# A change to a kernel

A Trainium2 kernel in Tile. Each change is traced through the code before it is run; then its result is given, and at the end why.

## The kernel

This version passes the check below. Parts that the changes do not touch are left out, as marked.

~~~python
from contextlib import ExitStack
import concourse.bass as bass
import concourse.tile as tile
from concourse import mybir
from concourse._compat import with_exitstack
from concourse.masks import make_identity
F32 = mybir.dt.float32
I32 = mybir.dt.int32
AF = mybir.ActivationFunctionType
ALU = mybir.AluOpType
AX = mybir.AxisListType
PSUM = bass.MemoryType.PSUM
DRAM = bass.MemoryType.DRAM
P = 128
H = W = 64
HW = H * W
HP = WP = H + 2
TAPS = 9
CH = 512
NCH = HW // CH
NE = 4
TOPK = 2
GN_EPS = 1e-5
BN_EPS = 1e-5
REACH = 2.0
SW = 8
NS = W // SW
NB = HW // NS // P
# ... lines 29 to 45 left out
NQ = HP * WP // P
TQ = 4
MARGIN = WP + 1
@with_exitstack
def deform_moe_conv(
# ... lines 51 to 62 left out
    expert_w: bass.AP,
    expert_b: bass.AP,
    shared_w: bass.AP,
# ... lines 66 to 70 left out
):
    nc = tc.nc
    B = x.shape[0]
    const = ctx.enter_context(tc.tile_pool(name="const", bufs=1))
    small = ctx.enter_context(tc.tile_pool(name="small", bufs=2))
    ydram = ctx.enter_context(tc.tile_pool(name="ydram", bufs=1, space=DRAM))
    gsel = const.tile([P, 32, 4], F32, name="gsel")
# ... lines 78 to 85 left out
    )
    gsel = gsel.rearrange("p a b -> p (a b)")
    nhalf = const.tile([P, 1], F32, name="nhalf")
    nc.gpsimd.memset(nhalf, -0.5)
    ident = const.tile([P, P], F32, name="ident")
    make_identity(nc, ident)
    db_sb = const.tile([P, 1], F32, name="db_sb")
    gamma_sb = const.tile([P, 1], F32, name="gamma_sb")
    beta_sb = const.tile([P, 1], F32, name="beta_sb")
    offb_sb = const.tile([P, 1], F32, name="offb_sb")
    lower = const.tile([P, NE, NE], F32, name="lower")
    nc.gpsimd.memset(lower, 1.0)
    nc.gpsimd.affine_select(
        out=lower, in_=lower, compare_op=ALU.is_gt, fill=0.0, base=0,
        pattern=[[1, NE], [-1, NE]], channel_multiplier=0,
    )
    gw_sb = const.tile([P, NE], F32, name="gw_sb")
    gb_sb = const.tile([P, NE], F32, name="gb_sb")
# ... lines 104 to 123 stand in the diff
        nc.vector.tensor_tensor(d, mv[:, 0:1], pm[:, 0:1], ALU.subtract)
        e = small.tile([P, 1], F32, name="e")
        nc.vector.scalar_tensor_tensor(e, d, d, mv[:, 1:2], ALU.mult, ALU.add)
        yield
        pv = ps.tile([P, CH], F32, name="pv", tag=tag)
        nc.tensor.matmul(pv[:, 0:1], lhsT=gsel, rhs=e, start=True, stop=True)
        gm = small.tile([P, 1], F32, name="gm")
        nc.vector.tensor_tensor(gm, mv[:, 0:1], d, ALU.subtract)
        scale = small.tile([P, 1], F32, name="scale")
        rsqrt(scale, pv[:, 0:1], GN_EPS)
        yield
        shift = small.tile([P, 1], F32, name="shift")
        nc.vector.scalar_tensor_tensor(shift, gm, -1.0, scale, ALU.mult, ALU.mult)
        pooled = small.tile([P, 1], F32, name="pooled")
        nc.vector.tensor_tensor(pooled, d, scale, ALU.mult)
        made.extend((scale, shift, pooled, gm))
    def idle(n):
        for _ in range(n):
            yield
    def padded(pool, name):
        t = pool.tile([P, HP, WP], F32, name=name)
        nc.vector.memset(t[:, 0, :], 0.0)
        nc.vector.memset(t[:, HP - 1, :], 0.0)
        nc.vector.memset(t[:, 1 : HP - 1, 0:1], 0.0)
        nc.vector.memset(t[:, 1 : HP - 1, WP - 1 : WP], 0.0)
        return t
    def by_windows():
        with ExitStack() as st:
            a1 = st.enter_context(tc.tile_pool(name="a1", bufs=1))
            a2 = st.enter_context(tc.tile_pool(name="a2", bufs=2))
            a3 = st.enter_context(tc.tile_pool(name="a3", bufs=3))
            a4 = st.enter_context(tc.tile_pool(name="a4", bufs=2))
            a5 = st.enter_context(tc.tile_pool(name="a5", bufs=2))
            a6 = st.enter_context(tc.tile_pool(name="a6", bufs=1))
            dram = st.enter_context(tc.tile_pool(name="dram", bufs=1, space=DRAM))
            ps_a = st.enter_context(tc.tile_pool(name="ps_a", bufs=2, space=PSUM))
            ps_o = st.enter_context(tc.tile_pool(name="ps_o", bufs=1, space=PSUM))
            ps_v = st.enter_context(tc.tile_pool(name="ps_v", bufs=3, space=PSUM))
            ps_y = st.enter_context(tc.tile_pool(name="ps_y", bufs=1, space=PSUM))
            st.enter_context(tc.manual_schedule())
            offw_sb = a6.tile([P, TAPS, 32], F32, name="offw_sb")
            dw_sb = a6.tile([P, TAPS, P], F32, name="dw_sb")
            base = a6.tile([P, 32], F32, name="base")
            grid = a6.tile([P, HAT], F32, name="grid")
            xs = a1.tile([P, HP, W], F32, name="xs")
            part = lambda c: xs[:, 1 + 8 * c : 9 + 8 * c, :].rearrange("p h w -> p (h w)")
            warm = const.tile([P, 1], F32, name="warm")
            nc.scalar.activation(warm, nhalf, AF.Sigmoid)
            for c in range(NCH):
# ... lines 173 to 207 left out
            def load(b, engine, n):
                for c in range(0, NCH, n):
                    engine.dma_start(
                        out=xs[:, 1 + 8 * c : 1 + 8 * (c + n), :].rearrange("p h w -> p (h w)"),
                        in_=x[b, :, c * CH : (c + n) * CH],
                    )
                    yield
            def positions(b, h):
                if h == 0:
                    made[b] = (
                        a2.tile([P, 2, NB, 4, 32], F32, name="om"),
                        a2.tile([P, NS, TAPS, NB], F32, name="msk"),
                    )
                return made[b]
            def transform(h, vt, *engines):
                e1, e2, e0, e3 = engines
                n = W // 4
                c0 = W // 2 * h
                even = lambda a, m: xs[:, :, c0 + a : c0 + a + 2 * m - 1 : 2]
                odd = lambda a, m: xs[:, :, c0 + a + 1 : c0 + a + 2 * m : 2]
                e1.tensor_tensor(vt[:, 1], even(0, n), odd(0, n), ALU.add)
                e2.tensor_tensor(vt[:, 2], odd(0, n), even(0, n), ALU.subtract)
                yield
                if h == 0:
                    e0.tensor_tensor(
                        vt[:, 0, :, 1:], odd(0, n - 1), odd(2, n - 1), ALU.subtract
                    )
                    e0.tensor_scalar(vt[:, 0, :, 0:1], odd(0, 1), -1.0, None, ALU.mult)
                    e3.tensor_tensor(vt[:, 3], even(0, n), even(2, n), ALU.subtract)
                else:
                    e0.tensor_tensor(vt[:, 0], odd(-2, n), odd(0, n), ALU.subtract)
                    e3.tensor_tensor(
                        vt[:, 3, :, : n - 1], even(0, n - 1), even(2, n - 1), ALU.subtract
                    )
                    e0.tensor_copy(vt[:, 3, :, n - 1 : n], even(2 * n - 2, 1))
# ... lines 243 to 256 left out
            def offsets(pc):
                half = a1.tile([P, H, SW // 2], F32, name="ohalf")
# ... lines 259 to 271 left out
            def turn(oc):
                po = ps_a.tile([P, NB, 4, 32], F32, name="po", tag="aux")
# ... lines 274 to 279 left out
            def reaches(b, h, flat):
                nc.vector.tensor_reduce(
                    reach[:, 2 * b + h : 2 * b + h + 1], flat[:, :, 0:18], AX.XY, ALU.max,
                    apply_absolute_value=True,
                )
            def place(b, h, flat):
                nc.vector.tensor_tensor(
                    made[b][0][:, h].rearrange("p a b c -> p (a b) c"), flat,
                    base.unsqueeze(1).to_broadcast([P, 4 * NB, 32]), ALU.add,
                )
            def mask(b, h):
                om, msk = made[b]
# ... lines 292 to 295 left out
            def table(b, engine, ps, tag):
                v = tables[b % 2].rearrange("(x r) (y c) -> r x y c", r=2, c=P)
                pairs = HP // 2
                for j0 in range(0, pairs, 4):
                    n = min(4, pairs - j0)
                    px = ps.tile([P, 4, P], F32, name="px", tag=tag)
                    for i in range(n):
                        r = 2 * (j0 + i)
                        nc.tensor.transpose(
                            px[:, i, :],
                            xs[:, r : r + 2, :].rearrange("p h w -> p (h w)"), ident,
                        )
                    tq = a2.tile([P, 4, P], F32, name="tq", bufs=5)
                    nc.scalar.copy(tq[:, :n, :], px[:, :n, :])
                    for r in range(2):
                        engine.dma_start(
                            out=v[r, 3 : 3 + W, 1 + j0 : 1 + j0 + n, :],
                            in_=tq[r * W : (r + 1) * W, :n, :],
                        )
                    yield
                tabled.add(b)
            def prepare(b):
                pace = 1 if b == 1 else 2
                stats = small.tile([P, NCH, 6], F32, name="stats")
                for c in range(NCH):
                    nc.vector.bn_stats(stats[:, c, :], part(c))
# ... lines 322 to 328 stand in the diff
                for c in range(NCH):
                    nc.scalar.activation(
                        part(c), part(c), AF.Identity, bias=shift, scale=scale
                    )
                    yield
                def half(h):
                    positions(b, h)
                    vt = a1.tile([P, 4, HP, W // 4], F32, name="vt")
                    yield from transform(h, vt, nc.vector, nc.gpsimd, nc.vector, nc.gpsimd)
                    if h == 1 and b + 1 < B:
                        loading.append(later(b + 1))
                    yield from idle(3)
                    got = []
                    for _ in convolve(vt, got):
                        yield from idle(pace)
                    for oc in offsets(*got):
                        yield
                    yield from idle(3)
                    flat = turn(oc)
                    reaches(b, h, flat)
                    place(b, h, flat)
                    yield
                    mask(b, h)
                    yield
                yield from half(0)
                yield from idle(2)
                for _ in table(b, nc.gpsimd, ps_a, "aux"):
                    yield from idle(pace)
                yield from half(1)
            def later(b):
                yield from idle(6)
                yield from load(b, nc.gpsimd, 2)
            def begin(coming):
                stats = small.tile([P, NCH, 6], F32, name="stats")
# ... lines 363 to 369 stand in the diff
                        nc.scalar.activation(
                            part(c), part(c), AF.Identity, bias=shift, scale=scale
                        )
                    else:
                        nc.vector.tensor_scalar(
                            part(c), part(c), scale, shift, ALU.mult, ALU.add
                        )
                positions(0, 0)
                tabling = table(0, nc.sync, ps_v, "pv")
                for _ in range(4):
                    next(tabling)
                vt = a1.tile([P, 4, HP, W // 4], F32, name="vt")
                run(transform(0, vt, nc.vector, nc.vector, nc.vector, nc.gpsimd))
                got = []
                for _ in convolve(vt, got):
                    for _ in range(2):
                        next(tabling, None)
                n = 4 * HP * W // 4
                vt = a5.tile([P, TAPS, CH], F32, name="val").rearrange("p k n -> p (k n)")
                vt = vt[:, :n].rearrange("p (k r t) -> p k r t", k=4, r=HP)
                run(transform(1, vt, nc.vector, nc.vector, nc.vector, nc.vector))
                run(load(1, nc.gpsimd, 2))
                wins[0] = windows(0)
                for oc in offsets(*got):
                    pass
# ... lines 395 to 398 left out
                next(hatting)
                mask(0, 0)
                for _ in range(2):
                    next(coming)
                run(hatting)
                smats[0] = matrix()
                room = a5.tile([P, TAPS, CH], F32, name="val").rearrange("p k n -> p (k n)")
# ... lines 406 to 408 left out
                room = a1.tile([P, 4, HP, W // 4], F32, name="vt")
                room = room.rearrange("p k r t -> p (k r t)")
                tps = [a3.tile([P, NSP], F32, name="tp") for _ in range(NQC - 1)]
# ... lines 412 to 418 left out
                got = []
# ... lines 420 to 449 left out
            def windows(i):
# ... lines 451 to 453 left out
                for h in range(2):
                    n = WIN // 2
                    src = bass.AP(
# ... lines 457 to 534 left out
            made = {}
# ... lines 536 to 553 left out
            def run(steps):
                for _ in steps:
                    pass
# ... lines 557 to 564 left out
            coming = rest()
# ... lines 566 to 594 left out
                            py = ps_y.tile([P, CH], F32, name="py")
# ... lines 596 to 609 left out
    def by_gathering():
        with ExitStack() as st:
            a1 = st.enter_context(tc.tile_pool(name="f1", bufs=1))
            a2 = st.enter_context(tc.tile_pool(name="f2", bufs=2))
# ... lines 614 to 617 left out
            ps_x = st.enter_context(tc.tile_pool(name="fx", bufs=1, space=PSUM))
            ps_t = st.enter_context(tc.tile_pool(name="ft", bufs=2, space=PSUM))
            ps_y = st.enter_context(tc.tile_pool(name="fy", bufs=2, space=PSUM))
            offw_sb = a1.tile([P, TAPS, 32], F32, name="foffw_sb")
            nc.sync.dma_start(out=offw_sb, in_=off_w)
            dw_sb = a1.tile([P, TAPS, P], F32, name="fdw_sb")
            nc.sync.dma_start(out=dw_sb, in_=dw)
            pad = padded(a1, "fpad")
            base = a1.tile([P, NT, 27], F32, name="fbase")
            gi = a1.tile([P, NT, 3, 3], I32, name="gi", tag="fl_i")
            bb = a1.tile([P, 27], F32, name="bb")
            nc.sync.dma_start(out=bb, in_=off_row.partition_broadcast(P))
            for half in range(2):
                rows = slice(64 * half, 64 * half + 64)
                nc.gpsimd.iota(
                    gi[rows], pattern=[[2, NT], [1, 3], [0, 3]], base=half - 1,
# ... lines 634 to 636 left out
            gj = a1.tile([P, NT, 3, 3], I32, name="gj", tag="fl_i")
            for half in range(2):
                rows = slice(64 * half, 64 * half + 64)
                nc.gpsimd.iota(
                    gj[rows], pattern=[[0, NT], [0, 3], [1, 3]], base=-1, channel_multiplier=1
# ... lines 642 to 644 left out
            nc.vector.tensor_tensor(
                base, base, bb.unsqueeze(1).to_broadcast([P, NT, 27]), ALU.add
            )
            table = dram.tile([MARGIN + HP * WP, 4 * P], F32, name="ftable")
            v = table.rearrange("r (s c) -> r s c", c=P)
            stat_d = dram.tile([B, P, NCH * 6], F32, name="stat_d")
            rest = HP * WP - NQ * P
            zeros = a1.tile([MARGIN, P], F32, name="fzeros")
            nc.gpsimd.memset(zeros, 0.0)
            for s in range(4):
                nc.sync.dma_start(out=v[:MARGIN, s, :], in_=zeros)
                r0 = MARGIN + NQ * P - s // 2 * WP - s % 2
                end = MARGIN + HP * WP
                nc.sync.dma_start(out=v[r0 : r0 + rest, s, :], in_=zeros[:rest])
                if r0 + rest < end:
                    nc.sync.dma_start(out=v[r0 + rest : end, s, :], in_=zeros[: end - r0 - rest])
            with tc.For_i(0, B, 1) as b:
                nc.sync.dma_start(
                    out=pad[:, 1 : H + 1, 1 : W + 1],
                    in_=x[bass.ds(b, 1)].rearrange("o c (h w) -> (o c) h w", w=W),
                )
                stats = small.tile([P, NCH, 6], F32, name="fstats")
# ... lines 667 to 673 stand in the diff
                    part = pad[:, 1 + 8 * c : 9 + 8 * c, 1 : W + 1]
                    nc.scalar.activation(part, part, AF.Identity, bias=shift, scale=scale)
                wts = a1.tile([P, NT, TAPS, 4], F32, name="wts")
                idx = a1.tile([P, NT, TAPS], I32, name="idx")
                for h in range(2):
                    po = ps_o.tile([P, TH, 32], F32, name="po")
                    for c in range(TH // TPC):
                        pc = ps_o.tile([32, CH], F32, name="pc")
                        r = 8 * (h * (TH // TPC) + c)
                        for k in range(TAPS):
                            ky, kx = divmod(k, 3)
                            nc.tensor.matmul(
                                pc,
                                lhsT=offw_sb[:, k, :],
                                rhs=pad[:, r + ky : r + ky + 8, kx : kx + W],
                                start=(k == 0),
                                stop=(k == TAPS - 1),
                            )
                        oc = a2.tile([32, CH], F32, name="oc", bufs=1)
# ... lines 693 to 698 left out
                    ts = slice(h * TH, (h + 1) * TH)
                    om = a1.tile([P, TH, 27], F32, name="fom")
                    nc.vector.tensor_tensor(om, po[:, :, 0:27], base[:, ts, :], ALU.add)
# ... lines 702 to 704 left out
                    nc.vector.tensor_scalar(pos, pos, -1.0, float(H), ALU.max, ALU.min)
                    fl_i = a1.tile([P, TH, 18], I32, name="fl_i")
                    nc.vector.tensor_copy(fl_i, pos)
                    fl = a1.tile([P, TH, 18], F32, name="fl")
                    nc.vector.tensor_copy(fl, fl_i)
                    up = a1.tile([P, TH, 18], F32, name="up")
                    nc.vector.tensor_tensor(up, fl, pos, ALU.is_gt)
                    nc.vector.tensor_tensor(fl, fl, up, ALU.subtract)
                    nc.vector.tensor_scalar(fl, fl, float(H - 1), None, ALU.min)
                    nc.vector.tensor_tensor(pos, pos, fl, ALU.subtract)
                    nc.vector.tensor_scalar(up, pos, -1.0, 1.0, ALU.mult, ALU.add)
                    lin = a1.tile([P, TH, TAPS], F32, name="lin")
                    nc.vector.scalar_tensor_tensor(
                        lin, fl[:, :, 0:9], float(WP), fl[:, :, 9:18], ALU.mult, ALU.add
                    )
                    nc.vector.tensor_scalar(
                        idx[:, ts, :], lin, float(MARGIN + WP + 1), None, ALU.add
# ... lines 722 to 734 left out
                for q in range(0, NQ, TQ):
                    n = min(TQ, NQ - q)
                    tq = a2.tile([P, TQ, P], F32, name="ftq")
                    px = ps_x.tile([P, 4, P], F32, name="px")
# ... lines 739 to 742 left out
                    for s in range(4):
                        r0 = MARGIN + q * P - s // 2 * WP - s % 2
# ... lines 745 to 749 left out
                for g in range(NCH):
                    py = ps_y.tile([P, CH], F32, name="py")
                    for k in range(TAPS):
                        pt = ps_t.tile([P, TPC, P], F32, name="pt")
                        for j in range(TPC):
# ... lines 755 to 765 left out
                            nc.scalar.activation(
                                acc, quad[:, 0:P], AF.Copy, scale=wts[:, t, k, 0:1]
                            )
                            for s in range(1, 4):
                                nc.vector.scalar_tensor_tensor(
                                    acc, quad[:, s * P : (s + 1) * P], wts[:, t, k, s : s + 1],
                                    acc, ALU.mult, ALU.add,
                                )
                            nc.tensor.transpose(pt[:, j, :], acc, ident)
                        val = ap4.tile([P, CH], F32, name="fval", bufs=2)
                        nc.scalar.copy(val, pt.rearrange("p j c -> p (j c)"))
                        nc.tensor.matmul(
                            py, lhsT=dw_sb[:, k, :], rhs=val, start=(k == 0),
                            stop=(k == TAPS - 1),
                        )
                    y = ap4.tile([P, NS, 8, SW], F32, name="fyt", bufs=2)
                    nc.scalar.activation(
                        y.rearrange("p s r c -> p r s c"),
                        py.rearrange("p (r s c) -> p r s c", r=8, s=NS),
                        AF.Identity, bias=db_sb,
                    )
                    nc.vector.bn_stats(yst[:, g, :], y.rearrange("p s r c -> p (s r c)"))
                    nc.sync.dma_start(
                        out=y_g[bass.ds(b, 1)].rearrange(
                            "o c (s r) -> (o c) s r", s=NS
                        )[:, :, 64 * g : 64 * g + 64],
                        in_=y.rearrange("p s r c -> p s (r c)"),
                    )
                nc.sync.dma_start(
                    out=stat_d[bass.ds(b, 1)].rearrange("o p n -> (o p) n"),
                    in_=yst.rearrange("p a b -> p (a b)"),
                )
            for b in range(B):
                nc.sync.dma_start(
                    out=ystats[:, b * NCH : (b + 1) * NCH, :].rearrange("p a b -> p (a b)"),
# ... lines 801 to 895 stand in the diff
                mine = biased.unsqueeze(2).to_broadcast([P, NE, NE])
# ... lines 897 to 905 stand in the diff
                wd = small.tile([P, NE], F32, name="wd")
                nc.vector.scalar_tensor_tensor(
                    wd, rank, TOPK - 0.5, score, ALU.is_lt, ALU.mult
                )
# ... lines 910 to 1022 stand in the diff
    with tc.If(is_far > 0):
        by_gathering()
        mixtures(y_g)
def kernel(**inputs):
    import numpy as _np
    import concourse.bacc as _bacc
    import concourse.tile as _tile
    from concourse import mybir as _mybir
    from concourse.bass_utils import run_bass_kernel_spmd as _run
    a = {k.replace("_conv_", "_"): _np.asarray(v) for k, v in inputs.items()}
    x = a["x"]
    batch, ch, hh, ww = x.shape
    rows = list(range(0, 18, 2)) + list(range(1, 18, 2)) + list(range(18, 27))
    taps = lambda w: w.reshape(w.shape[0], w.shape[1], 9)
    off_w = _np.zeros((ch, 9, 32), x.dtype)
    off_w[:, :, :27] = taps(a["L0_off_w"])[rows].transpose(1, 2, 0)
    off_b = _np.zeros((4, 32), x.dtype)
    off_b[:, :27] = a["L0_off_b"][rows]
    pix, tap = _np.arange(P)[:, None], _np.arange(9)[None, :]
    wbase = _np.zeros((P, 32), x.dtype)
    wbase[:, 0:9] = pix // SW % 2 + tap // 3 + 2
    wbase[:, 9:18] = pix % SW + tap % 3 + 2
    q = _np.arange(WR)
    wgrid = _np.concatenate([q % 4 * 2 + q // 4, _np.arange(WCX)]).astype(x.dtype)
    laid = [
# ... lines 1048 to 1050 left out
        ("dw", taps(a["L0_w"]).transpose(1, 2, 0)),
# ... lines 1052 to 1057 left out
        ("expert_w", a["L1_expert_w"].reshape(4, ch, ch, 9).transpose(2, 0, 3, 1)),
        ("expert_b", a["L1_expert_b"].T),
        ("shared_w", taps(a["L1_shared_w"]).transpose(1, 2, 0)),
        ("shared_b", a["L1_shared_b"].reshape(-1, 1)),
        ("off_row", a["L0_off_b"][rows].reshape(1, 27)),
# ... lines 1063 to 1084 left out
~~~

## The check

Each version is built for the chip and then run in the instruction-level simulator with its race detector on. The run must end, and the outputs must be finite and agree with the reference within bounds. A version can fail by a data race, a semaphore race, a deadlock, NaN or inf, wrong values, a read of memory that it has not written, or a refusal by the build. The simulator fills memory that was never written with NaN and refuses most reads of bytes that still belong to an earlier tile. Tile gives a tile its slot at its first write; tiles of one tag take their slots in the order in which the code first writes them, while other ready work may be reordered; a deadlock over slots is found when the kernel is built. The race detector takes semaphore waits and drains, with what follows from them, as order. Queue order serves between TensorE's matmuls and transposes, except in the row-tile case below; on another engine it does not order a compute instruction's write after an earlier compute instruction's read, whatever the distance. It also counts as data races, when nothing orders them, two engines on one PSUM bank and 32-partition quadrant, reads included; two matmuls from different row tiles of one tiling mode into one bank and quadrant; and two Pool instructions in which different Q7 cores both read or both write the same 16 partitions, the cores being counted from each operand's start partition. A wait on an engine's compute instruction covers its earlier compute instructions. Most reads of SBUF or PSUM bytes last written under another tensor's name are refused, padding included.

## Change 1, to the kernel above

~~~diff
--- before.py
+++ after.py
@@ -104,20 +104,16 @@
     gbias_sb = const.tile([P, NE], F32, name="gbias_sb")
     eb_sb = const.tile([P, NE], F32, name="eb_sb")
     sb_sb = const.tile([P, 1], F32, name="sb_sb")
-    border = const.tile([P, 2 * WP], F32, name="border")
-    nc.gpsimd.memset(border, 0.0)
     y_w = [ydram.tile([P, HW], F32, name=f"y_w{b}") for b in range(B)]
     y_g = ydram.tile([B, P, HW], F32, name="y_g")
     ystats = const.tile([P, B * NCH, 6], F32, name="ystats")
+    xmv = const.tile([P, B, 2], F32, name="xmv")
     reach = const.tile([P, B * 2], F32, name="reach")
     def rsqrt(dst, var, eps):
         ve = small.tile([P, 1], F32, name="ve")
         nc.vector.tensor_scalar(ve, var, eps, None, ALU.add)
         nc.gpsimd.tensor_tensor(dst, ve, nhalf, ALU.pow)
-    def group_affine(stats, ps, tag, made):
-        mv = small.tile([P, 2], F32, name="mv")
-        nc.vector.bn_aggr(mv, stats)
-        yield
+    def group_affine(mv, ps, tag, made):
         pm = ps.tile([P, CH], F32, name="pm", tag=tag)
         nc.tensor.matmul(pm[:, 0:1], lhsT=gsel, rhs=mv[:, 0:1], start=True, stop=True)
         d = small.tile([P, 1], F32, name="d")
@@ -322,7 +318,9 @@
                     yield
                 yield from idle(2 if b > 1 else 1)
                 affine = []
-                for _ in group_affine(stats, ps_a, "aux", affine):
+                nc.vector.bn_aggr(xmv[:, b, :], stats)
+                yield from idle(2)
+                for _ in group_affine(xmv[:, b, :], ps_a, "aux", affine):
                     yield from idle(2)
                 scale, shift = affine[:2]
                 yield
@@ -363,7 +361,8 @@
                 for c in range(NCH):
                     nc.vector.bn_stats(stats[:, c, :], part(c))
                 affine = []
-                run(group_affine(stats, ps_a, "aux", affine))
+                nc.vector.bn_aggr(xmv[:, 0, :], stats)
+                run(group_affine(xmv[:, 0, :], ps_a, "aux", affine))
                 scale, shift = affine[:2]
                 for c in range(NCH):
                     if c in (1, 4, 6):
@@ -667,7 +666,9 @@
                 for c in range(NCH):
                     nc.vector.bn_stats(stats[:, c, :], pad[:, 1 + 8 * c : 9 + 8 * c, 1 : W + 1])
                 affine = []
-                for _ in group_affine(stats, ps_x, "px", affine):
+                mv = small.tile([P, 2], F32, name="fmv")
+                nc.vector.bn_aggr(mv, stats)
+                for _ in group_affine(mv, ps_x, "px", affine):
                     pass
                 scale, shift = affine[:2]
                 for c in range(NCH):
@@ -801,95 +802,44 @@
                     in_=stat_d[b],
                 )
     def mixtures(ys):
-        ymv = const.tile([P, 2], F32, name="ymv")
-        nc.vector.bn_aggr(ymv, ystats)
-        yscale = const.tile([P, 1], F32, name="yscale")
-        rsqrt(yscale, ymv[:, 1:2], BN_EPS)
-        nc.vector.tensor_tensor(yscale, yscale, gamma_sb, ALU.mult)
-        yshift = const.tile([P, 1], F32, name="yshift")
-        nc.vector.tensor_tensor(yshift, ymv[:, 0:1], yscale, ALU.mult)
-        nc.vector.tensor_tensor(yshift, beta_sb, yshift, ALU.subtract)
         with ExitStack() as st:
-            b0 = st.enter_context(tc.tile_pool(name="b0", bufs=4))
+            b4 = st.enter_context(tc.tile_pool(name="b4", bufs=4))
             b1 = st.enter_context(tc.tile_pool(name="b1", bufs=1))
             b2 = st.enter_context(tc.tile_pool(name="b2", bufs=2))
             b3 = st.enter_context(tc.tile_pool(name="b3", bufs=3))
             ps_s = st.enter_context(tc.tile_pool(name="ps_s", bufs=2, space=PSUM))
-            ps_m = st.enter_context(tc.tile_pool(name="ps_m", bufs=3, space=PSUM))
-            sw_sb = b1.tile([P, TAPS, P], F32, name="sw_sb")
-            ew_sb = b1.tile([P, NE, TAPS, P], F32, name="ew_sb")
+            ps_m = st.enter_context(tc.tile_pool(name="ps_m", bufs=2, space=PSUM))
+            st.enter_context(tc.manual_schedule())
             QR = 16
-            RC = 8
+            NQ = H // QR
+            QN = QR * W
+            TW = W // 4
             VR = H // 2 + 2
+            ORDER = (1, 3, 2, 4, 0, 5)
+            def run(steps):
+                for _ in steps:
+                    pass
             def load(b, q):
-                yt = b0.tile([P, NS, QR * SW], F32, name="yt")
+                yt = b4.tile([P, NS, QR * SW], F32, name="yt")
                 nc.sync.dma_start(
                     out=yt,
                     in_=ys[b].rearrange("p (s n) -> p s n", s=NS)[
                         :, :, q * QR * SW : (q + 1) * QR * SW
                     ],
                 )
-                xt = b0.tile([P, QR, W], F32, name="xt")
-                nc.sync.dma_start(
-                    out=xt.rearrange("p h w -> p (h w)"),
-                    in_=x[b, :, q * QR * W : (q + 1) * QR * W],
-                )
-                return yt, xt
-            def residual(b, made):
-                add = nc.gpsimd if b else nc.vector
-                early = b > 1
-                stats = small.tile([P, NCH, 6], F32, name="stats")
-                x1 = b3.tile([P, HP, WP], F32, name="x1")
-                loads = [load(b, 0), load(b, 1)]
-                yield
-                for q in range(H // QR):
-                    yt, xt = loads[q]
-                    part = x1[:, 1 + q * QR : 1 + (q + 1) * QR, 1 : W + 1]
-                    nc.scalar.activation(
-                        part.rearrange("p r (s c) -> p r s c", c=SW),
-                        yt.rearrange("p s (r c) -> p r s c", c=SW),
-                        AF.Relu, bias=yshift, scale=yscale,
-                    )
-                    yield
-                    add.tensor_tensor(part, part, xt, ALU.add)
-                    if q + 2 < H // QR:
-                        loads.append(load(b, q + 2))
-                        if b == 0 and q == 1:
-                            nc.sync.dma_start(out=sw_sb, in_=shared_w)
-                            nc.sync.dma_start(out=ew_sb, in_=expert_w)
-                    yield
-                    for c in range(2):
-                        nc.vector.bn_stats(
-                            stats[:, 2 * q + c, :], part[:, c * RC : (c + 1) * RC, :]
-                        )
-                    yield from idle(2 if early else 1)
-                affine = []
-                for _ in group_affine(stats, ps_s, "pss", affine):
-                    yield from idle(3 if early else 1)
-                scale, _, pooled, gm = affine
-                yield from idle(2 if early else 0)
+                return yt.rearrange("p s (r c) -> p s r c", c=SW)
+            def quarter(x1, q):
+                return x1[:, q * QN : (q + 1) * QN]
+            def in_strips(part):
+                return part.rearrange("p (r s c) -> p s r c", s=NS, c=SW)
+            def gate(got):
                 pg = ps_s.tile([P, NE], F32, name="pg", tag="pss")
                 nc.tensor.matmul(
-                    pg, lhsT=pooled.to_broadcast([P, P]), rhs=gw_sb, start=True, stop=True
-                )
-                nc.scalar.activation(
-                    x1[:, 0 : HP : HP - 1, :], border.rearrange("p (a b) -> p a b", a=2),
-                    AF.Identity, bias=gm,
-                )
-                nc.scalar.activation(
-                    x1[:, 1 : HP - 1, 0 : WP : WP - 1],
-                    border[:, : 2 * H].rearrange("p (a b) -> p a b", b=2), AF.Identity, bias=gm,
-                )
-                gm2 = small.tile([P, 1], F32, name="gm2")
-                nc.vector.tensor_scalar(gm2, gm, -2.0, None, ALU.mult)
-                wmix = b2.tile([P, TAPS, P], F32, name="wmix")
-                nc.vector.tensor_scalar(wmix, sw_sb, scale, None, ALU.mult)
-                yield
+                    pg, lhsT=got["pooled"].to_broadcast([P, P]), rhs=gw_sb, start=True, stop=True
+                )
                 score = small.tile([P, NE], F32, name="score")
                 nc.vector.tensor_tensor(score, pg, gb_sb, ALU.add)
                 nc.scalar.activation(score, score, AF.Sigmoid)
-                v0 = b3.tile([P, 4, VR, W // 2], F32, name="v")
-                differences(x1, v0, 0)
                 yield
                 biased = small.tile([P, NE], F32, name="biased")
                 nc.vector.tensor_tensor(biased, score, gbias_sb, ALU.add)
@@ -897,9 +847,9 @@
                 others = biased.unsqueeze(1).to_broadcast([P, NE, NE])
                 ahead = small.tile([P, NE, NE], F32, name="ahead")
                 nc.vector.tensor_tensor(ahead, others, mine, ALU.is_equal)
-                nc.vector.tensor_tensor(ahead, ahead, lower, ALU.mult)
                 more = small.tile([P, NE, NE], F32, name="more")
                 nc.vector.tensor_tensor(more, others, mine, ALU.is_gt)
+                nc.vector.tensor_tensor(ahead, ahead, lower, ALU.mult)
                 nc.vector.tensor_tensor(ahead, ahead, more, ALU.add)
                 rank = small.tile([P, NE], F32, name="rank")
                 nc.vector.tensor_reduce(rank, ahead, AX.X, ALU.add)
@@ -910,113 +860,248 @@
                 tot = small.tile([P, 1], F32, name="tot")
                 nc.vector.tensor_reduce(tot, wd, AX.X, ALU.add)
                 nc.vector.reciprocal(tot, tot)
-                nc.vector.tensor_scalar(wd, wd, tot, None, ALU.mult)
+                got["wd"] = b3.tile([P, NE], F32, name="wds")
+                nc.vector.tensor_scalar(got["wd"], wd, tot, got["scale6"], ALU.mult, ALU.mult)
+                yield
                 mb = small.tile([P, NE], F32, name="mb")
                 nc.vector.tensor_tensor(mb, eb_sb, wd, ALU.mult)
-                bmix = small.tile([P, 1], F32, name="bmix")
-                nc.vector.tensor_reduce(bmix, mb, AX.X, ALU.add)
-                nc.vector.tensor_tensor(bmix, bmix, sb_sb, ALU.add)
-                nc.vector.tensor_scalar(wd, wd, scale, None, ALU.mult)
+                bsum = small.tile([P, 1], F32, name="bsum")
+                nc.vector.tensor_reduce(bsum, mb, AX.X, ALU.add)
+                got["bmix"] = b3.tile([P, 1], F32, name="bmix")
+                nc.vector.scalar_tensor_tensor(
+                    got["bmix"], bsum, tot, sb_sb, ALU.mult, ALU.add
+                )
+            def transform(got, h):
+                img = got["x1"][:, 31 * h * W : (31 * h + VR - 1) * W]
+                img = img.rearrange("p (r w) -> p r w", w=W)
+                v = b3.tile([P, 6, VR, TW], F32, name="v")
+                nc.gpsimd.memset(v[:, :, (VR - 1) * h, :], 0.0)
+                vi = v[:, :, 1 - h : VR - h, :]
+                d = b1.tile([P, VR - 1, W], F32, name="d")
+                nc.vector.tensor_tensor(
+                    d[:, :, 1 : W - 1], img[:, :, 2:W], img[:, :, 0 : W - 2], ALU.subtract
+                )
+                yield
+                a = b1.tile([P, VR - 1, TW, 2], F32, name="a")
+                x4 = img.rearrange("p r (t k) -> p r t k", k=4)
+                nc.vector.scalar_tensor_tensor(
+                    a, x4[:, :, :, 0:2], -4.0, x4[:, :, :, 2:4], ALU.mult, ALU.add
+                )
+                yield
+                d4 = d.rearrange("p r (t k) -> p r t k", k=4)
+                for k, c in ((3, 2.0), (4, -2.0)):
+                    nc.vector.scalar_tensor_tensor(
+                        vi[:, k], d4[:, :, :, 1], c, d4[:, :, :, 2], ALU.mult, ALU.add
+                    )
+                yield
+                gm = got["gm"]
+                nc.vector.tensor_scalar(d[:, :, 0:1], img[:, :, 1:2], gm, None, ALU.subtract)
+                nc.vector.tensor_scalar(
+                    d[:, :, W - 1 : W], img[:, :, W - 2 : W - 1], -1.0, gm, ALU.mult, ALU.add
+                )
+                nc.vector.scalar_tensor_tensor(
+                    vi[:, 0:6:5].rearrange("p k r t -> p r t k"),
+                    d4[:, :, :, 0:2], -4.0, d4[:, :, :, 2:4], ALU.mult, ALU.add,
+                )
+                yield
+                a1, a2 = a[:, :, :, 0], a[:, :, :, 1]
+                nc.vector.tensor_tensor(vi[:, 2], a2, a1, ALU.subtract)
+                nc.vector.scalar_tensor_tensor(vi[:, 1], a1, got["gm6"], a2, ALU.add, ALU.add)
+                got["v"].append(v)
+            def weigh(got):
+                taps = got["wmix"].rearrange("p (y x) o -> p x y o", x=3)
+                g0, g1, g2 = (taps[:, i] for i in range(3))
+                u = b2.tile([P, 4, 3, P], F32, name="u")
+                for k, c, f in ((0, 1.0, 1.0), (2, 0.25, 0.5)):
+                    e = b1.tile([P, 3, P], F32, name="e")
+                    nc.vector.scalar_tensor_tensor(e, g0, c, g2, ALU.mult, ALU.add)
+                    for i in range(2):
+                        nc.vector.scalar_tensor_tensor(
+                            u[:, k + i], g1, f - 2 * f * i, e, ALU.mult, ALU.add
+                        )
+                    yield
+                got["u"] = {0: g0, 5: g2, **{k: u[:, k - 1] for k in range(1, 5)}}
+            def affine(got, mv):
+                made = []
+                for _ in group_affine(mv, ps_s, "pss", made):
+                    yield
+                scale, _, got["pooled"], got["gm"] = made
+                for name, src, c in (("gm6", got["gm"], 6.0), ("scale6", scale, 1 / 6)):
+                    got[name] = b3.tile([P, 1], F32, name=name)
+                    nc.vector.tensor_scalar(got[name], src, c, None, ALU.mult)
+                got["wmix"] = b3.tile([P, TAPS, P], F32, name="wmix")
+                nc.scalar.activation(got["wmix"], sw_sb, AF.Copy, scale=got["scale6"])
+            def residual(b):
+                yield from idle(5 if b > 1 else 0)
+                got = image[b]
+                x1 = got["x1"] = b3.tile([P, HW], F32, name="x1")
+                yts = [load(b, q) for q in range(NQ)]
+                yield
+                rsum = small.tile([P, NQ], F32, name="rsum")
+                for q in range(NQ):
+                    nc.scalar.activation(
+                        in_strips(quarter(x1, q)), yts[q], AF.Relu, bias=yshift, scale=yscale,
+                        accum_out=rsum[:, q : q + 1],
+                    )
+                    if q % 2:
+                        half = slice((q - 1) * QN, (q + 1) * QN)
+                        nc.gpsimd.dma_start(out=x1[:, half], in_=x[b, :, half], accum_op=ALU.add)
+                    yield
+                yield from idle(2)
+                mv = small.tile([P, 2], F32, name="mv")
+                ymean = small.tile([P, 1], F32, name="ymean")
+                nc.vector.tensor_reduce(ymean, rsum, AX.X, ALU.add)
+                nc.vector.scalar_tensor_tensor(
+                    mv[:, 0:1], ymean, 1.0 / HW, xmv[:, b, 0:1], ALU.mult, ALU.add
+                )
+                minus = small.tile([P, 1], F32, name="minus")
+                nc.vector.tensor_scalar(minus, mv[:, 0:1], -1.0, None, ALU.mult)
+                yield from idle(2)
+                squares = small.tile([P, NQ], F32, name="squares")
+                for q in range(NQ):
+                    junk = b1.tile([P, QN], F32, name="junk")
+                    nc.scalar.activation(
+                        junk, quarter(x1, q), AF.Square, bias=minus,
+                        accum_out=squares[:, q : q + 1],
+                    )
+                    yield
+                yield
+                var = small.tile([P, 1], F32, name="var")
+                nc.vector.tensor_reduce(var, squares, AX.X, ALU.add)
+                nc.vector.tensor_scalar(mv[:, 1:2], var, 1.0 / HW, None, ALU.mult)
+                yield
+                for _ in affine(got, mv):
+                    yield from idle(2)
+                yield from idle(2)
+                for _ in gate(got):
+                    yield
                 yield
                 for e in range(NE):
                     nc.vector.scalar_tensor_tensor(
-                        wmix, ew_sb[:, e], wd[:, e : e + 1], wmix, ALU.mult, ALU.add
-                    )
-                    yield
-                sums(x1, v0, 0, gm2)
-                yield
-                taps = wmix.rearrange("p (y x) o -> p y x o", x=3)
-                u = b2.tile([P, 3, 3, P], F32, name="u")
-                even = b2.tile([P, 3, P], F32, name="even")
-                nc.vector.tensor_tensor(even, taps[:, :, 0], taps[:, :, 2], ALU.add)
-                nc.vector.tensor_tensor(u[:, 0], even, taps[:, :, 1], ALU.add)
-                nc.vector.tensor_tensor(u[:, 1], even, taps[:, :, 1], ALU.subtract)
-                nc.vector.tensor_scalar(u[:, 2], taps[:, :, 2], -1.0, None, ALU.mult)
-                made[b] = (
-                    x1, v0, gm2, bmix,
-                    lambda k, ky: taps[:, ky, 0] if k == 0 else u[:, k - 1, ky],
-                )
-            def differences(x1, v, r0):
-                rows = slice(r0, r0 + VR)
-                nc.vector.tensor_tensor(
-                    v[:, 0 : 4 : 3].rearrange("p k r t -> p r t k"),
-                    x1[:, rows, 0:W].rearrange("p r (t k) -> p r t k", k=2),
-                    x1[:, rows, 2 : W + 2].rearrange("p r (t k) -> p r t k", k=2),
-                    ALU.subtract,
-                )
-            def sums(x1, v, r0, gm2):
-                rows = slice(r0, r0 + VR)
-                nc.vector.scalar_tensor_tensor(
-                    v[:, 1], x1[:, rows, 1 : W : 2], gm2, x1[:, rows, 2 : W + 1 : 2],
-                    ALU.add, ALU.add,
-                )
-                nc.vector.tensor_tensor(
-                    v[:, 2], x1[:, rows, 2 : W + 1 : 2], x1[:, rows, 1 : W : 2], ALU.subtract
-                )
-            def second(x1, gm2, halves):
-                v1 = b3.tile([P, 4, VR, W // 2], F32, name="v")
-                differences(x1, v1, H // 2)
-                yield
-                sums(x1, v1, H // 2, gm2)
-                halves.append(v1)
-            def output(b, q, pm, x1, bmix, last):
-                half = b2.tile([P, RC, W // 2], F32, name="half")
-                nc.scalar.activation(half, pm[:, 1], AF.Identity, bias=bmix, scale=0.5)
-                yield
-                ot = b2.tile([P, RC, W // 2, 2], F32, name="ot", bufs=4)
-                for i, c in enumerate((0.5, -0.5)):
+                        got["wmix"], ew_sb[:, e], got["wd"][:, e : e + 1], got["wmix"],
+                        ALU.mult, ALU.add,
+                    )
+                    yield
+                yield from idle(3 if b > 1 else 0)
+                yield from weigh(got)
+                got["v"] = []
+                yield from transform(got, 0)
+            def output(b, q, pm, got):
+                e = b2.tile([P, 2, QR, TW], F32, name="e13")
+                nc.scalar.activation(e[:, 0], pm[:, 0], AF.Identity, bias=got["bmix"], scale=-1.0)
+                nc.scalar.activation(e[:, 1], pm[:, 1], AF.Copy, scale=-1.0)
+                yield
+                s = b2.tile([P, 2, QR, TW], F32, name="s")
+                nc.vector.tensor_tensor(s, e, pm[:, 2:4], ALU.subtract)
+                yield
+                d = b2.tile([P, 2, QR, TW], F32, name="ds")
+                nc.vector.tensor_tensor(d, e, pm[:, 2:4], ALU.add)
+                yield
+                ot = b3.tile([P, QR, TW, 4], F32, name="ot")
+                for i, r, c in ((2, s, -4.0), (1, d, -2.0), (0, s, -1.0), (3, d, -8.0)):
                     nc.vector.scalar_tensor_tensor(
-                        ot[:, :, :, i], pm[:, 2], c, half, ALU.mult, ALU.add
-                    )
-                yield
-                for i in range(2):
-                    nc.vector.tensor_tensor(ot[:, :, :, i], ot[:, :, :, i], pm[:, 3 * i], ALU.add)
-                yield
-                ot = ot.rearrange("p r t k -> p r (t k)")
+                        ot[:, :, :, i], r[:, 1], c, r[:, 0], ALU.mult, ALU.add
+                    )
+                    if i == 1:
+                        yield
+                for i, k, c in ((0, 4, 1.5), (3, 5, 6.0)):
+                    nc.vector.scalar_tensor_tensor(
+                        ot[:, :, :, i], pm[:, k], c, ot[:, :, :, i], ALU.mult, ALU.add
+                    )
+                yield
+                ot = ot.rearrange("p r t k -> p (r t k)")
+                last = b == B - 1 and q >= NQ - 2
                 (nc.vector if last else nc.gpsimd).tensor_tensor(
-                    ot, ot, x1[:, 1 + q * RC : 1 + (q + 1) * RC, 1 : W + 1], ALU.add
-                )
-                nc.sync.dma_start(
-                    out=out[b, :, q * RC * W : (q + 1) * RC * W],
-                    in_=ot.rearrange("p r w -> p (r w)"),
-                )
-            made = {}
-            coming = {0: residual(0, made), 1: residual(1, made)}
-            st.enter_context(tc.manual_schedule())
-            def run(steps):
-                for _ in steps:
-                    pass
-            run(coming.pop(0))
+                    ot, ot, quarter(got["x1"], q), ALU.add
+                )
+                nc.sync.dma_start(out=out[b, :, q * QN : (q + 1) * QN], in_=ot)
+            image = [{} for _ in range(B)]
+            got = image[0]
+            x1 = got["x1"] = b3.tile([P, HW], F32, name="x1")
+            yts = []
+            for q in range(NQ):
+                yts.append(load(0, q))
+                nc.sync.dma_start(out=quarter(x1, q), in_=x[0, :, q * QN : (q + 1) * QN])
+            sw_sb = b1.tile([P, TAPS, P], F32, name="sw_sb")
+            ew_sb = b1.tile([P, NE, TAPS, P], F32, name="ew_sb")
+            nc.sync.dma_start(out=sw_sb, in_=shared_w)
+            nc.sync.dma_start(out=ew_sb, in_=expert_w)
+            ymv = b1.tile([P, 2], F32, name="ymv")
+            nc.vector.bn_aggr(ymv, ystats)
+            yscale = b1.tile([P, 1], F32, name="yscale")
+            rsqrt(yscale, ymv[:, 1:2], BN_EPS)
+            nc.vector.tensor_tensor(yscale, yscale, gamma_sb, ALU.mult)
+            yshift = b1.tile([P, 1], F32, name="yshift")
+            nc.vector.tensor_tensor(yshift, ymv[:, 0:1], yscale, ALU.mult)
+            nc.vector.tensor_tensor(yshift, beta_sb, yshift, ALU.subtract)
+            for q in range(NQ):
+                nc.scalar.activation(yts[q], yts[q], AF.Relu, bias=yshift, scale=yscale)
+            for q in range(NQ):
+                part = in_strips(quarter(x1, q))
+                (nc.gpsimd if q > 1 else nc.vector).tensor_tensor(part, part, yts[q], ALU.add)
+            second = residual(1)
+            for _ in range(9):
+                next(second)
+            stats = small.tile([P, NCH, 6], F32, name="stats")
+            for c in range(NCH):
+                nc.vector.bn_stats(stats[:, c, :], x1[:, c * CH : (c + 1) * CH])
+            mv = small.tile([P, 2], F32, name="mv")
+            nc.vector.bn_aggr(mv, stats)
+            got["v"] = []
+            turning = transform(got, 0)
+            next(turning)
+            for _ in affine(got, mv):
+                next(turning)
+            gating = gate(got)
+            next(gating)
+            next(turning)
+            run(gating)
+            taps = got["wmix"].rearrange("p (y x) o -> p x y o", x=3)
+            for i in (0, 2, 1):
+                for e in range(NE):
+                    nc.vector.scalar_tensor_tensor(
+                        taps[:, i], ew_sb[:, e].rearrange("p (y x) o -> p x y o", x=3)[:, i],
+                        got["wd"][:, e : e + 1], taps[:, i], ALU.mult, ALU.add,
+                    )
+            run(turning)
+            run(weigh(got))
+            coming = {1: second}
             before = iter(())
             for b in range(B):
                 if b in coming:
                     run(coming.pop(b))
-                x1, v0, gm2, bmix, weight = made.pop(b)
-                halves = [v0]
-                late = second(x1, gm2, halves)
-                for q in range(H // RC):
-                    if q == 4:
+                got = image[b]
+                if b + 2 < B:
+                    coming[b + 2] = residual(b + 2)
+                late = transform(got, 1)
+                plan = [(q, k) for q in range(NQ) for k in ORDER]
+                if b == 0:
+                    early = [(q, k) for q in range(2) for k in (0, 5)]
+                    plan = early + [s for s in plan if s not in early]
+                pms, left = {}, {q: 6 for q in range(NQ)}
+                for n, (q, k) in enumerate(plan):
+                    if n == 11 or q == 2:
                         run(late)
-                        if b + 2 < B:
-                            coming[b + 2] = residual(b + 2, made)
-                    v = halves[q // 4]
-                    pm = ps_m.tile([P, 4, RC, W // 2], F32, name="pm")
-                    for k in (1, 2, 0, 3):
-                        for ky in range(3):
-                            r = RC * (q % 4) + ky
-                            nc.tensor.matmul(
-                                pm[:, k],
-                                lhsT=weight(k, ky),
-                                rhs=v[:, k, r : r + RC, :],
-                                start=(ky == 0),
-                                stop=(ky == 2),
-                            )
-                        next(before, None)
-                        for steps in coming.values():
-                            next(steps, None)
-                    if q in (0, 1):
+                    if q not in pms:
+                        pms[q] = ps_m.tile([P, 6, QR, TW], F32, name="pm")
+                    for ky in range(3):
+                        r = QR * (q % 2) + ky
+                        nc.tensor.matmul(
+                            pms[q][:, ORDER.index(k)],
+                            lhsT=got["u"][k][:, ky],
+                            rhs=got["v"][q // 2][:, k, r : r + QR, :],
+                            start=(ky == 0),
+                            stop=(ky == 2),
+                        )
+                    next(before, None)
+                    if n % 2:
                         next(late, None)
-                    before = output(b, q, pm, x1, bmix, b == B - 1 and q >= 6)
+                    for steps in coming.values():
+                        next(steps, None)
+                    left[q] -= 1
+                    if not left[q]:
+                        run(before)
+                        before = output(b, q, pms.pop(q), got)
             run(before)
     is_far = by_windows()
     mixtures(y_w)
~~~

### Trace

1. Hunks, in order.
   - `border` leaves `const`; `xmv` [P,B,2] is added.
   - `group_affine` takes a finished `mv` and loses `bn_aggr` plus one yield.
   - `prepare`, `begin` and the gathering path call `bn_aggr` themselves, into `xmv[:, b, :]`, `xmv[:, 0, :]` and `fmv`.
   - `mixtures` is rewritten: flat `x1` [P,HW], six-term transform `v` [P,6,34,16], `u` [P,4,3,P], `pm` [P,6,16,16] with `bufs=2`, accumulating DMAs on gpsimd, new tags `junk`, `d`, `a`, `e`, `wds`, `bmix`, `gm6`, `scale6`.
   - The gate, `output` and the main loop (24 steps per image) are redone.

2. Callers of `group_affine`. The old first yield gave `idle(2)` in `prepare`; the new text has `bn_aggr` then `idle(2)`, so the pacing is the same. `xmv[:, b]` is computed from `stats` before the in-place affine on `part(c)`, so it holds raw x statistics. The gathering branch reads the same `xmv`. Whether left-out lines still use `border` is not visible.

3. PSUM. `pm` is 6·256·4 = 6144 B, 3 banks; two buffers make 6, `pss` adds 2, total 8. Slots (0,1), (2,3), (4,5) each share a bank. Does `start` of one slot damage its neighbour? It clears bits and not data, as the Trainium skill's PSUM page says, and each group's three `ky` matmuls finish before the next group starts. The early steps for b=0 also keep groups whole (slots 4 and 5 of both tiles). No partial sum is lost.

4. PSUM slots. For b=0, q0 ends at n=7, q1 at n=11, where `run(before)` finishes `output(0,0)`; `pms[2]` is first written at n=12. For b≥1, `pms[1]` is first written at n=6; the last `pm` read of the previous image's q=3 is the fifth section, at n=4. Readers work on a complete `pm` while PE writes the other tile's banks. No cycle, no shared bank.

5. SBUF in bytes. b3: v 13056·3=39168, x1 49152, wmix 13824, ot 12288. b4: yt 16384. b1: d 8448, a 4224, e 1536, junk 4096, sw 4608, ew 18432. b2: u 12288, e13+s+ds 12288. Sum 196736, plus about 500 for small b1/b3 tiles. Visible `const` and `small` add roughly 5 to 6 KB for a moderate B. The limit is about 208 KiB, so some 10 KB stay free; left-out const tiles and B are unseen.

6. `d` and `a` have one buffer and serve both `late` and a residual's `transform(got, 0)`. Can they interleave? `late` has 4 yields, so its sections run at n=1,3,5,7,9. A residual with b>1 yields 5, 1, 4, 2, 2, 4, 1, 1, 4, 2, 2, 1, 4, 3, 2 = 38 times before the transform, which starts at next #39, that is n=14 of its second loop, and ends at n=18. Residual(1) has used 9 of its 30 and starts at n=21 of loop 0; sections run at 21, 22, 23, and `run(coming.pop(1))` finishes it before loop 1. The windows never overlap.

7. Small tiles with two slots. `gm` now lives until `late`. Residual(b+2) writes its `gm` at next #23, n=22 of loop b; `late` of b ended at n=9, so only b+1's is alive. `mv`: residual(1) takes one, image 0 the other; residual(2) writes at n=12, after residual(1)'s last read at n=6. `minus`: residual(1)'s last read is n=3. These close by count.

8. Larger rotations. Fourth `x1` (residual(3), loop 1) is first written at its seventh next, n=6; the final section of `output(0,3)` reads `x1_0` at n=5, and `next(before)` precedes `coming`. `u` of b+2 is made in loop b+1, when `u_b` is finished. `v` order is v00, v01, v10, v11: v11's first write at n=1 of loop 1 needs v00, last read at n=11 of loop 0. `wmix` is read as `g0`/`g2` through loop b and has three slots, its fourth user coming in loop 1. `yt`: residual(1) loads after image 0's adds are in the program. `junk` and b1 `e` are written and read inside one section.

9. Is the transform right? D[w]=X[w+1]−X[w−1]. v0 = −4D[4t]+D[4t+2] = 4d0−5d2+d4; v5 = −4D[4t+1]+D[4t+3] = 4d1−5d3+d5; v1 = a1+a2+6gm, whose coefficients sum to −6; v2 = a2−a1; v3, v4 = ±2D[4t+1]+D[4t+2]. Edges D[0]=X1−gm and D[63]=gm−X62 match zero padding after centring. Weights carry scale/6: u1,u2 = g0+g2±g1, u3,u4 = g0/4+g2±g1/2.

10. Output. s=(bias−M1−M2, −M3−M4), ds=(bias−M1+M2, −M3+M4). ot0 = s0−s1+1.5M0; ot1 = ds0−2ds1; ot2 = s0−4s1; ot3 = ds0−8ds1+6M5. With the 1/6 these are the F(4,3) formulas: 1.5/6 = 1/4, 6/6 = 1. `ORDER.index` puts M1, M3, M2, M4, M0, M5 in slots 0 to 5, matching `pm[:, 0]`, `pm[:, 1]`, `pm[:, 2:4]`, 4 and 5.

11. Rows. h=0: img rows 0..32 into v rows 1..33, row 0 zero. h=1: rows 31..63 into 0..32, row 33 zero. The last matmul has q%2=1, ky=2, rows 18..33. All rows are written, by Vector and by the gpsimd memset, over disjoint bytes.

12. Gate and statistics. `wds` = wd·tot·scale/6; `bmix` = bsum·tot+sb, with bsum from the unnormalised wd. The mean is the ReLU sum/HW plus `xmv`; the variance is Square with bias −mean, over HW. `wmix` starts as sw·scale6 before the experts. For image 0, `gm` is read in section 4 of `turning`, after the `affine` loop completes; `gm6` in section 5.

13. Accumulating DMA: fp32 into SBUF from gpsimd, legal on the SWDGE path. It must follow both Relu writes of its half and precede Square; each pair shares `x1` bytes, so Tile puts semaphores there. Residual(1) issues both halves, and its squares come at n=0. Nothing else accesses the half meanwhile. How the builder treats `accum_out` on a pattern with three free dimensions is not shown; the Trainium skill says the accumulator sums along the free dimension.

14. Operand legality. Each `pm` read on Vector is the only PSUM tensor input; matmul outputs have 256 columns; pointer-scalar pairs are both F32. The 3-free-dimension patterns have the same rank as the removed `differences`, but `differences` used `tensor_tensor` and those in `transform` go to `scalar_tensor_tensor`, so the rank alone does not show them legal. All start at partition 0, so no quadrant or Q7 conflict arises.

15. Weighing. No fault was followed to failure. The riskiest new access is the single-buffer `d`/`a` shared by `late` and the coming residual; it is closed by `if n % 2: next(late, None)` against the 38 yields. Remaining doubt lies in `accum_out`, the accumulate DMA and unseen sizes. The forecast is a pass.

Verdict before the run: it passes the check (chance of passing: 77 in 100).

### Result

The version passed the check.

## Why change 1 passed

A near version deadlocked:

~~~text
DeadlockException: Deadlock detected!
Tile x1_9881 (needed by I-9901, InstActivation from kernel.py::941) is waiting for a slot of tag 'x1' (without tag= or offset=, a tile's tag is its name) of pool 'b3' (bufs=3); all of that tag's slots are held by x1_9406, x1_9441, x1_9567.
Tile d_9954 (needed by I-9955, InstTensorTensor from kernel.py::881) is waiting for a slot of tag 'd' (without tag= or offset=, a tile's tag is its name) of pool 'b1' (bufs=1); all of that tag's slots are held by d_9897.
If the tiles on a line above must be live at the same time, raise bufs= for their tag or give some of them another tag.
  line 1164, in kernel: with _tile.TileContext(nc) as tc:
~~~

From that version to this one:

~~~diff
--- before.py
+++ after.py
@@ -933,4 +933,5 @@
                 nc.scalar.activation(got["wmix"], sw_sb, AF.Copy, scale=got["scale6"])
             def residual(b):
+                yield from idle(5 if b > 1 else 0)
                 got = image[b]
                 x1 = got["x1"] = b3.tile([P, HW], F32, name="x1")
@@ -982,4 +983,5 @@
                     )
                     yield
+                yield from idle(3 if b > 1 else 0)
                 yield from weigh(got)
                 got["v"] = []
~~~

`x1` has three slots in `b3`, and `d` one in `b1`. Under `manual_schedule`, a tile's first write must come after the code's last use of the tile whose slot it takes, where that use waits, by data or by queue order, for that write or for work behind it.

Loop 1 advances `output(0,3)`, `late`, `residual(2)` and `residual(3)` together. `output` reads `quarter(got["x1"], q)` in its sixth section, at n=5. The opening `idle(5 if b > 1 else 0)` moves `residual(3)`'s first `x1` write to its seventh next, n=6. Without it the write comes at n=1, ahead of that read. The message shows this: an activation waits for `x1` while three tiles hold its slots.

`late` writes `d` at n=1 and last reads it at n=7; its last read of `a` is at n=9. With both idles, `residual(2)` reaches `transform(got, 0)` after 38 yields, at n=14. Without them it takes 30 yields, and `d` is wanted at n=6 while the tile of `late` still has reads to come: likely d_9954 against d_9897. The first idle alone would give n=11 (not run); `idle(3 if b > 1 else 0)` adds three steps.

The slot rule comes from the message and the check; the step numbers come from the code.

On a chip. No chip run of this version is shown, and a pass in the simulator leaves that open.

The trace in hindsight. The forecast was right. Steps 6 and 8 decided it, with the two real orders: `d`/`a` at n=14 to 18 against n=1 to 9, and `x1` at n=6 after n=5.

Step 7 is false in "residual(1)'s last read at n=6": `gm` reads `mv[:, 0:1]` in the second section of `group_affine`, its 18th next, n=8, still before n=12.

Step 8 is false in "its fourth user coming in loop 1": `residual(3)` writes `wmix` at its 25th next, n=0 of loop 2. It is also false in "`junk` and b1 `e` are written and read": `junk` is never read.

Step 5's total rested on unseen tiles and step 13 left `accum_out` open; the pass settles space, the build's acceptance of `accum_out` and the accumulating DMA, in the simulator.

To carry over. When interleaved generators share a tag under a manual schedule, count the nexts to each first write and to the last read of the tile whose slot it needs, including the order of the `next` calls inside one step. Here the `idle` counts decide whether the kernel builds.
